# A change to a kernel

A Trainium2 kernel in raw Bass. Each change is traced through the code before it is run; then its result is given, and at the end why.

## The inputs

From the reference program:

~~~python
kernel_name = 'mk_xattn_seq_d2_seqx_r2_2a613f'
~~~

The reference program's inputs, by name, type and shape:

~~~text
x: float32 [2, 2048, 512]
ctx_1024: float32 [2, 77, 512]
mask_BxSxS2_ik0: int32 [2, 2048, 77]
L0_xattn_Wq: float32 [512, 512]
L0_xattn_bq: float32 [512]
L0_xattn_Wk: float32 [512, 512]
L0_xattn_bk: float32 [512]
L0_xattn_Wv: float32 [512, 512]
L0_xattn_bv: float32 [512]
L1_xattn_W_qkv: float32 [1536, 512]
L1_xattn_b_qkv: float32 [1536]
L1_xattn_W_o: float32 [512, 512]
L1_xattn_b_o: float32 [512]
L1_xattn_ln_gamma: float32 [512]
L1_xattn_ln_beta: float32 [512]
~~~

## The kernel

This version passes the check below. Parts that the changes do not touch are left out, as marked.

~~~python
from contextlib import ExitStack
import concourse.bass as bass
from concourse import mybir
F32 = mybir.dt.float32
F32R = mybir.dt.float32r
I32 = mybir.dt.int32
ALU = mybir.AluOpType
ACT = mybir.ActivationFunctionType
AX_X = mybir.AxisListType.X
BATCH, SEQ, DIM, KEYS = 2, 2048, 512, 77
HEADS = 16
HEAD_DIM = DIM // HEADS
P = 128
CH = DIM // P
GROUP_HEADS = P // HEAD_DIM
TILES = 4
BLOCK = TILES * P
BLOCKS = BATCH * SEQ // BLOCK
UNITS = BLOCKS * CH
GCOLS = GROUP_HEADS * KEYS
KC = 3
KROWS = -(-GCOLS // KC)
KSTART = [min(c * KROWS, GCOLS - KROWS) for c in range(KC)]
NEG = -1000000000.0
LN_EPS = 1e-05
SCALE = 1.0 / float(HEAD_DIM) ** 0.5
TURN = 2 * CH
FIRST = TURN
TURNS = 2
LOOP_END = FIRST + TURN * TURNS
SP_TURNS = 2
OUT_SHARE = [5, 5, 5, 8, 7, 8, 7, 3, 3, 3, 3, 3]
STEPS = UNITS + 6
def xattn_kernel(nc, xT, x, mask, ctxT, w0k, w0q, w0v, w1q, w1k, w1v, w1o, cols, rows, out):
    with ExitStack() as ctx:
        def sb(name, shape, dt=F32, stack=ctx):
            return stack.enter_context(nc.sbuf_tensor(name, shape, dt))
        def sem(name):
            return ctx.enter_context(nc.semaphore(name))
        with ExitStack() as prep:
            raw1 = sb("raw1", [P, CH, DIM], F32, prep)
            v1_h = sb("v1_h", [KEYS, BATCH, DIM], F32R, prep)
            v1_l = sb("v1_l", [KEYS, BATCH, DIM], F32R, prep)
            ctxT_sb = sb("ctxT_sb", [P, CH, BATCH * KEYS], F32, prep)
            v1T = sb("v1T", [P, CH, BATCH * KEYS], F32, prep)
            raw3 = sb("raw3", [P, CH, DIM], F32, prep)
            v0o = sb("v0o", [KEYS, BATCH, DIM], F32, prep)
            raw0 = sb("raw0", [P, CH, DIM], F32, prep)
            raw2 = sb("raw2", [P, CH, DIM], F32, prep)
            v0T = sb("v0T", [P, CH, BATCH * KEYS], F32, prep)
            k0T = sb("k0T", [P, CH, BATCH * KEYS], F32, prep)
            k1T = sb("k1T", [P, CH, BATCH * KEYS], F32, prep)
            bq0_wide = sb("bq0_wide", [P, CH, P], F32, prep)
            bo_sb = sb("bo_sb", [P, DIM], F32, prep)
        ct_h = sb("ct_h", [P, 2, CH, BLOCK], F32R)
        ct_l = sb("ct_l", [P, 2, CH, BLOCK], F32R)
        pt_h = sb("pt_h", [KROWS, KC, BLOCK], F32R)
        pt_l = sb("pt_l", [KROWS, KC, BLOCK], F32R)
        prob = sb("prob", [P, 2, TILES, GCOLS])
        y = sb("y", [P, TILES, DIM])
        wq_h = sb("wq_h", [P, CH, DIM], F32R)
        wq_l = sb("wq_l", [P, CH, DIM], F32R)
        wo_h = sb("wo_h", [P, CH, DIM], F32R)
        wo_l = sb("wo_l", [P, CH, DIM], F32R)
# ... lines 65 to 68 left out
        v0_h = sb("v0_h", [KEYS, BATCH, DIM], F32R)
        v0_l = sb("v0_l", [KEYS, BATCH, DIM], F32R)
# ... lines 71 to 75 left out
        rows_sb = sb("rows_sb", [P, 2, DIM])
# ... lines 77 to 87 left out
        p0_h = sb("p0_h", [KEYS, 2, BLOCK], F32R)
        p0_l = sb("p0_l", [KEYS, 2, BLOCK], F32R)
# ... lines 90 to 94 left out
        bn6 = sb("bn6", [P, TILES, 6])
        both = sb("both", [P, TILES, 3])
        diff = sb("diff", [P, TILES])
        within = sb("within", [P, TILES])
        between = sb("between", [P, TILES])
        ve = sb("ve", [P, TILES])
        rs = sb("rs", [P, TILES])
        nb = sb("nb", [P, TILES])
        bank = [ctx.enter_context(nc.psum_tensor(f"bank{n}", [P, 512], F32)) for n in range(8)]
        ps_q, ps_s, ps_t, ps_pv, ps_out, ps_0 = bank[0], bank[1:3], bank[3:5], bank[5], bank[6], bank[7]
        ld_ctx, ld_cols, ld_rows = sem("ld_ctx"), sem("ld_cols"), sem("ld_rows")
        ld_w0k, ld_w0q, ld_w0v, ld_w1q = [sem("ld_w0k0"), sem("ld_w0k1")], [sem("ld_w0q0"), sem("ld_w0q1")], sem("ld_w0v"), sem("ld_w1q")
        ld_w1k, ld_w1v, ld_w1o = sem("ld_w1k"), sem("ld_w1v"), sem("ld_w1o")
        ld_xT, ld_mask, ld_bo = sem("ld_xT"), sem("ld_mask"), sem("ld_bo")
        ld_x = [sem(f"ld_x{t}") for t in range(TILES)]
        vd_placed = sem("vd_placed")
        stored = [sem(f"stored{t}") for t in range(TILES)]
        mm_k0T, mm_a0, mm_c0, mm_v0T = sem("mm_k0T"), sem("mm_a0"), sem("mm_c0"), sem("mm_v0T")
        mm_v0, mm_u, mm_k1T, mm_v1T, mm_v1 = sem("mm_v0"), sem("mm_u"), sem("mm_k1T"), sem("mm_v1T"), sem("mm_v1")
# ... lines 114 to 116 left out
        a0_ready, c0_ready, bq0_ready, u_ready, v0o_ready = sem("a0_ready"), sem("c0_ready"), sem("bq0_ready"), sem("u_ready"), sem("v0o_ready")
        v0_h_ready, v0_ready, kd_h_ready, kd_ready = sem("v0_h_ready"), sem("v0_ready"), sem("kd_h_ready"), sem("kd_ready")
        v1_ready, wq_ready, wo_ready = sem("v1_ready"), sem("wq_ready"), sem("wo_ready")
        ident_zero, ident_ready, kd_zero, vd_zero, const_ready = sem("ident_zero"), sem("ident_ready"), sem("kd_zero"), sem("vd_zero"), sem("const_ready")
        q_done, s_done, t_done, pv_done, out_done = sem("q_done"), sem("s_done"), sem("t_done"), sem("pv_done"), sem("out_done")
        l0_done, p0t_done = sem("l0_done"), sem("p0t_done")
        qh_ready, exp_done, pth_ready, cth_ready = sem("qh_ready"), sem("exp_done"), sem("pth_ready"), sem("cth_ready")
        xh_ready, exp0_done, p0h_ready, z_done = sem("xh_ready"), sem("exp0_done"), sem("p0h_ready"), sem("z_done")
        ql_ready, max_done, sum_done, rcp_done = sem("ql_ready"), sem("max_done"), sem("sum_done"), sem("rcp_done")
        ptl_ready, ctl_ready, y_done, bn_done, nb_done = sem("ptl_ready"), sem("ctl_ready"), sem("y_done"), sem("bn_done"), sem("nb_done")
        both_done, diff_done, within_done, between_done, var_done = sem("both_done"), sem("diff_done"), sem("within_done"), sem("between_done"), sem("var_done")
        neg0_done, kept0_done = sem("neg0_done"), sem("kept0_done")
        add0_done, sel0_done, max0_done, sub0_done = sem("add0_done"), sem("sel0_done"), sem("max0_done"), sem("sub0_done")
        sum0_done, rcp0_done, prob0_done, p0l_ready = sem("sum0_done"), sem("rcp0_done"), sem("prob0_done"), sem("p0l_ready")
        prob_done, xl_ready = sem("prob_done"), sem("xl_ready")
        rs_done, gamma_done, beta_done = sem("rs_done"), sem("gamma_done"), sem("beta_done")
        def units(i, k):
            return TURN * i + k
        def tiles(i, k, t):
            return TILES * TURN * i + TILES * k + t
        def chunks(i, k, c):
            return KC * TURN * i + KC * k + c
        def blocks(i, b):
            return 2 * i + b
        def wait(eng, semaphore, count):
            if not (type(count) is int and count <= 0):
                eng.wait_ge(semaphore, count)
        def unit_exists(i, k):
            return type(i) is not int or 0 <= k < UNITS
        def block_exists(i, b):
            return type(i) is not int or 0 <= b < BLOCKS
        def run(eng, step):
            for k in range(FIRST):
                step(0, k)
            with eng.Fori(0, TURNS) as i:
                for k in range(FIRST, FIRST + TURN):
                    step(i, k)
            for k in range(LOOP_END, STEPS):
                step(0, k)
        def part3(a_h, a_l, b_h, b_l):
            return ((a_h, b_h), (a_l, b_h), (a_h, b_l))
        def f32(ap):
            return ap.bitcast(F32)
        def wide(ap, n):
            return ap.unsqueeze(2).to_broadcast([ap.shape[0], ap.shape[1], n])
        block = ctx.enter_context(nc.Block())
        @block.sync
        def _(sp):
# ... lines 165 to 178 left out
            def next_inputs(i, b):
                if not block_exists(i, b + 1):
                    return
                j = i + (b + 1) // 2
                wait(sp, xl_ready, CH * blocks(i, b + 1))
                wait(sp, sel0_done, blocks(i, b + 1))
                sp.dma_start(x_raw[:].rearrange("p c t -> p (c t)"), xT[(b + 1) % 2, j]).then_inc(ld_xT, 16)
                sp.dma_start(mask_sb[:].rearrange("p t k -> p (t k)"), mask[(b + 1) % 2, j]).then_inc(ld_mask, 16)
            def load_rows(i, b, t):
                if not block_exists(i, b):
                    return
                wait(sp, stored[t], 16 * blocks(i, b))
                sp.dma_start(y[:, t, :], x[b % 2, TILES * (i + b // 2) + t]).then_inc(ld_x[t], 16)
            def store(i, b):
                if not block_exists(i, b):
                    return
                for t in range(TILES):
                    wait(sp, beta_done, TILES * blocks(i, b) + t + 1)
                    sp.dma_start(out[b % 2, i + b // 2, t], y[:, t, :]).then_inc(stored[t], 16)
                    if t > 0:
                        load_rows(i, b + 1, t - 1)
                load_rows(i, b + 1, TILES - 1)
            next_inputs(0, 0)
            sp.wait_ge(vd_zero, 2)
            for part, blocks_of, ready in ((v1_h, vd_h, v1_h_ready), (v1_l, vd_l, v1_ready)):
                sp.wait_ge(ready, BATCH)
                for c in range(KC):
                    done = KSTART[c] if c == 0 else KSTART[c - 1] + KROWS
                    while done < KSTART[c] + KROWS:
                        head, key = divmod(done, KEYS)
                        m = min(KEYS - key, KSTART[c] + KROWS - done)
                        r = done - KSTART[c]
                        own = slice(head * HEAD_DIM, (head + 1) * HEAD_DIM)
                        sp.dma_start(
                            f32(blocks_of[r:r + m]).rearrange("r b g c d -> r (b g) c d")[:, :, c, own],
                            f32(part[key:key + m]).rearrange("r b (g d) -> r (b g) d", d=P)[:, :, own],
                        ).then_inc(vd_placed, 16)
                        done += m
            sp.wait_ge(v0o_ready, BATCH)
            sp.wait_ge(kd_ready, GROUP_HEADS)
            for t in range(TILES):
                load_rows(0, 0, t)
            next_inputs(0, 1)
            with sp.Fori(0, SP_TURNS) as i:
                for b in (2, 3):
                    next_inputs(i, b)
                    store(i, b - 2)
            for b in range(2 + 2 * SP_TURNS, BLOCKS + 2):
                next_inputs(0, b)
                store(0, b - 2)
            for t in range(TILES):
                sp.wait_ge(stored[t], 16 * BLOCKS)
        @block.gpsimd
        def _(pool):
            def x_rest(i, b, c):
                if not block_exists(i, b):
                    return
                wait(pool, xh_ready, CH * blocks(i, b) + c + 1)
                nc.gpsimd.tensor_tensor(x_l[:, c], x_raw[:, c], f32(x_h[:, c]), ALU.subtract).then_inc(xl_ready, 1)
            nc.gpsimd.memset(ident[:], 0.0).then_inc(ident_zero, 1)
            pool.wait_ge(ident_zero, 1)
            nc.gpsimd.affine_select(out=ident[:], in_=ident[:], compare_op=ALU.not_equal, fill=1.0, base=0,
                                    pattern=[[-1, P]], channel_multiplier=1).then_inc(ident_ready, 1)
            nc.gpsimd.memset(minus_half[:], -0.5).then_inc(const_ready, 1)
            for part in (kd_h, kd_l):
                nc.gpsimd.memset(f32(part[:]), 0.0).then_inc(kd_zero, 1)
            for c in range(CH):
                x_rest(0, 0, c)
            for part in (vd_h, vd_l):
                nc.gpsimd.memset(f32(part[:]), 0.0).then_inc(vd_zero, 1)
            def wo_rest(c):
                pool.wait_ge(wo_h_ready, c + 1)
                nc.gpsimd.tensor_tensor(wo_l[:, c], raw3[:, c], f32(wo_h[:, c]), ALU.subtract).then_inc(wo_ready, 1)
            def scale_probs(i, k, t):
                if not unit_exists(i, k):
                    return
                wait(pool, rcp_done, tiles(i, k, t) + 1)
                ap = prob[:, k % 2, t].rearrange("p (h k) -> p h k", k=KEYS)
                nc.gpsimd.tensor_tensor(ap, ap, wide(rc[:, k % 2, t], KEYS), ALU.mult).then_inc(prob_done, 1)
            def root(i, b, h):
                if not block_exists(i, b):
                    return
                own = slice(2 * h, 2 * h + 2)
                wait(pool, var_done, 2 * blocks(i, b) + h + 1)
                nc.gpsimd.tensor_tensor(rs[:, own], ve[:, own], minus_half[:, own], ALU.pow).then_inc(rs_done, 1)
# ... lines 264 to 271 left out
            def step(i, k):
                g, b = k % CH, k // CH
                scale_probs(i, k - 1, 3)
                if type(i) is int and k == 1:
                    wo_rest(0)
                if g == 3:
                    x_rest(i, b + 1, 2)
                    x_rest(i, b + 1, 3)
                if g == 0:
                    affine(i, b - 2, 0)
                scale_probs(i, k, 0)
                if type(i) is int and k == 1:
                    wo_rest(1)
                if g == 1:
                    affine(i, b - 2, 2)
                scale_probs(i, k, 1)
                if type(i) is int and k == 1:
                    wo_rest(2)
                if g == 3:
                    root(i, b - 1, 0)
                if g == 0:
                    root(i, b - 2, 1)
                    affine(i, b - 2, 1)
                scale_probs(i, k, 2)
                if type(i) is int and k == 1:
                    wo_rest(3)
                if g == 2:
                    x_rest(i, b + 1, 0)
                    x_rest(i, b + 1, 1)
                if g == 1:
                    affine(i, b - 2, 3)
            pool.wait_ge(ld_rows, 16)
            pool.wait_ge(const_ready, 1)
            run(pool, step)
        @block.scalar
        def _(act):
            act.dma_start(cols_sb[:].rearrange("p a c -> p (a c)"), cols).then_inc(ld_cols, 16)
            act.dma_start(mask_sb[:].rearrange("p t k -> p (t k)"), mask[0, 0]).then_inc(ld_mask, 16)
            flat = rows.rearrange("(o n) -> o n", o=1)
            act.dma_start(bo_sb[:], flat[:, 2 * DIM:3 * DIM].to_broadcast([P, DIM])).then_inc(ld_bo, 16)
            act.dma_start(rows_sb[:].rearrange("p a d -> p (a d)"),
                          flat[:, 0:2 * DIM].to_broadcast([P, 2 * DIM])).then_inc(ld_rows, 16)
            def leave(banks, made, to, bias, ready, scale=1.0):
                for c in range(CH):
                    act.wait_ge(made, c // 2 + 1)
                    src = banks[c // 2][:, 0:2 * BATCH * KEYS].rearrange("p (e k) -> p e k", e=2)[:, c % 2]
                    nc.scalar.activation(to[:, c], src, ACT.Identity, bias=bias[:, c:c + 1], scale=scale).then_inc(ready, 1)
            def round_x(i, b, first, last):
                if not block_exists(i, b):
                    return
# ... lines 322 to 331 left out
            def round_p0(i, b):
                if not block_exists(i, b):
                    return
                wait(act, p0t_done, blocks(i, b) + 1)
                nc.scalar.activation(p0_h[:, b % 2], ps_0[0:KEYS, :], ACT.Copy).then_inc(p0h_ready, 1)
            def round_q(i, k):
                if not unit_exists(i, k):
                    return
                wait(act, q_done, units(i, k) + 1)
                nc.scalar.activation(q_h[:, k % 2], ps_q[:], ACT.Identity,
                                     bias=cols_sb[:, 3, k % CH:k % CH + 1]).then_inc(qh_ready, 1)
            act.wait_ge(ld_cols, 16)
            leave(bank[1:3], mm_k0T, k0T, cols_sb[:, 1], k0T_ready)
            round_x(0, 0, 0, CH)
            leave(bank[5:7], mm_v0T, v0T, cols_sb[:, 2], v0T_ready)
            exp0(0, 0)
            act.wait_ge(ld_w1q, 16)
            for c in range(CH):
                nc.scalar.activation(wq_h[:, c], raw2[:, c], ACT.Copy).then_inc(wq_h_ready, 1)
            act.wait_ge(bk1_ready, 1)
            leave(bank[1:3], mm_k1T, k1T, bk1_scaled, k1T_ready, scale=SCALE)
            for b in range(BATCH):
                act.wait_ge(mm_u, b + 1)
                nc.scalar.activation(u_h[:, b], bank[5 + b][0:KEYS, :], ACT.Copy).then_inc(u_h_ready, 1)
            round_p0(0, 0)
            round_q(0, 0)
            def exps(i, k, t):
                if not unit_exists(i, k):
                    return
                wait(act, max_done, tiles(i, k, t) + 1)
                for h in range(GROUP_HEADS):
                    own = slice(h * KEYS, (h + 1) * KEYS)
                    e = nc.scalar.activation(prob[:, k % 2, t, own], ps_s[t % 2][:, own], ACT.Exp, bias=mx[:, k % 2, t, h:h + 1])
                e.then_inc(exp_done, 1)
            def round_pt(i, k, c):
                if not unit_exists(i, k):
                    return
                wait(act, t_done, chunks(i, k, c) + 1)
                nc.scalar.activation(pt_h[:, c], ps_t[c % 2][0:KROWS, :], ACT.Copy).then_inc(pth_ready, 1)
            def round_ct(i, k):
                if not unit_exists(i, k):
                    return
                wait(act, pv_done, units(i, k) + 1)
                nc.scalar.activation(ct_h[:, k // CH % 2, k % CH], ps_pv[:], ACT.Copy).then_inc(cth_ready, 1)
            def normalise(i, b, t):
                if not block_exists(i, b):
                    return
                wait(act, nb_done, 2 * blocks(i, b) + t // 2 + 1)
                nc.scalar.activation(y[:, t], y[:, t], ACT.Identity, bias=nb[:, t:t + 1],
                                     scale=rs[:, t:t + 1]).then_inc(z_done, 1)
            def step(i, k):
                g, b = k % CH, k // CH
                round_pt(i, k - 2, 2)
                exps(i, k, 0)
                if g == 0:
                    normalise(i, b - 2, 1)
                if g == 3:
                    round_p0(i, b + 1)
                if g == 1:
                    normalise(i, b - 2, 2)
                exps(i, k, 1)
                round_ct(i, k - 2)
                if g == 1:
                    normalise(i, b - 2, 3)
                    exp0(i, b + 1)
                round_pt(i, k - 1, 0)
                if type(i) is int and k == 0:
                    leave(bank[5:7], mm_v1T, v1T, cols_sb[:, 5], v1T_ready)
                exps(i, k, 2)
                round_q(i, k + 1)
                if type(i) is int and k == 0:
                    for v in range(BATCH):
                        act.wait_ge(mm_v1, v + 1)
                        nc.scalar.activation(v1_h[:, v], bank[5 + v][0:KEYS, :], ACT.Copy).then_inc(v1_h_ready, 1)
                round_pt(i, k - 1, 1)
                if g == 2:
                    round_x(i, b + 1, 0, 2)
                exps(i, k, 3)
                if type(i) is int and k == 0:
                    act.wait_ge(ld_w1o, 16)
                    for c in range(CH):
                        nc.scalar.activation(wo_h[:, c], raw3[:, c], ACT.Copy).then_inc(wo_h_ready, 1)
                if g == 2:
                    round_x(i, b + 1, 2, CH)
                if g == 3:
                    normalise(i, b - 1, 0)
            run(act, step)
        @block.vector
        def _(dve):
            def layer0_scores(i, b):
                if not block_exists(i, b):
                    return
                n = blocks(i, b)
                v = slice(b % 2 * KEYS, (b % 2 + 1) * KEYS)
                wait(dve, l0_done, n + 1)
                nc.vector.tensor_tensor(m0[:], ps_0[:, 0:TILES * KEYS].rearrange("p (t k) -> p t k", k=KEYS),
                                        c0[:, v].unsqueeze(1).to_broadcast([P, TILES, KEYS]), ALU.add).then_inc(add0_done, 1)
                wait(dve, ld_mask, 16 * (n + 1))
                nc.vector.tensor_scalar(n0[:], mask_sb[:], 0.0, NEG, ALU.is_equal, ALU.mult).then_inc(neg0_done, 1)
                wait(dve, add0_done, n + 1)
                wait(dve, neg0_done, n + 1)
                nc.vector.scalar_tensor_tensor(out=m0[:], in0=n0[:], scalar=0.0, in1=m0[:],
                                               op0=ALU.is_equal, op1=ALU.mult).then_inc(kept0_done, 1)
                wait(dve, kept0_done, n + 1)
                nc.vector.tensor_tensor(m0[:], m0[:], n0[:], ALU.add).then_inc(sel0_done, 1)
            def layer0_shift(i, b):
                if not block_exists(i, b):
# ... lines 439 to 454 left out
            def p0_rest(i, b):
                if not block_exists(i, b):
                    return
                wait(dve, p0h_ready, blocks(i, b) + 1)
                nc.vector.tensor_tensor(p0_l[:, b % 2], ps_0[0:KEYS, :], f32(p0_h[:, b % 2]),
                                        ALU.subtract).then_inc(p0l_ready, 1)
            def q_rest(i, k):
# ... lines 462 to 464 left out
                nc.vector.scalar_tensor_tensor(out=q_l[:, k % 2], in0=ps_q[:], scalar=cols_sb[:, 3, k % CH:k % CH + 1],
                                               in1=f32(q_h[:, k % 2]), op0=ALU.add, op1=ALU.subtract).then_inc(ql_ready, 1)
            dve.wait_ge(ld_cols, 16)
            nc.vector.tensor_copy(bq0_wide[:], wide(cols_sb[:, 0], P)).then_inc(bq0_ready, 1)
            nc.vector.tensor_scalar(bk1_scaled[:], cols_sb[:, 4], SCALE, None, ALU.mult).then_inc(bk1_ready, 1)
            for h in range(2):
                dve.wait_ge(mm_a0, h + 1)
                nc.vector.tensor_copy(a0[:, 2 * h:2 * h + 2].rearrange("p c k -> p (c k)"),
                                      bank[3 + h][:, 0:2 * BATCH * KEYS]).then_inc(a0_ready, 1)
            dve.wait_ge(mm_c0, 1)
            nc.vector.tensor_copy(c0[:], ps_0[:, 0:BATCH * KEYS]).then_inc(c0_ready, 1)
# ... lines 476 to 478 left out
            for c in range(CH):
                dve.wait_ge(wq_h_ready, c + 1)
                nc.vector.tensor_tensor(wq_l[:, c], raw2[:, c], f32(wq_h[:, c]), ALU.subtract).then_inc(wq_ready, 1)
            layer0_probs(0, 0)
            dve.wait_ge(kd_zero, 2)
            dve.wait_ge(k1T_ready, CH)
            for h in range(GROUP_HEADS):
                own, at = slice(h * HEAD_DIM, (h + 1) * HEAD_DIM), slice(h * KEYS, (h + 1) * KEYS)
                nc.vector.tensor_copy(kd_h[own, :, :, at],
                                      k1T[own].rearrange("p c (b k) -> p b c k", b=BATCH)).then_inc(kd_h_ready, 1)
            for h in range(GROUP_HEADS):
                own, at = slice(h * HEAD_DIM, (h + 1) * HEAD_DIM), slice(h * KEYS, (h + 1) * KEYS)
                dve.wait_ge(kd_h_ready, h + 1)
                nc.vector.tensor_tensor(kd_l[own, :, :, at], k1T[own].rearrange("p c (b k) -> p b c k", b=BATCH),
                                        f32(kd_h[own, :, :, at]), ALU.subtract).then_inc(kd_ready, 1)
            for b in range(BATCH):
                dve.wait_ge(u_h_ready, b + 1)
                nc.vector.tensor_tensor(u_l[:, b], bank[5 + b][0:KEYS, :], f32(u_h[:, b]), ALU.subtract).then_inc(u_ready, 1)
            p0_rest(0, 0)
            dve.wait_ge(ld_bo, 16)
            for b in range(BATCH):
                dve.wait_ge(mm_v0, b + 1)
                nc.vector.tensor_tensor(v0o[:, b], bank[3 + b][0:KEYS, :], bo_sb[0:KEYS], ALU.add).then_inc(v0o_ready, 1)
            q_rest(0, 0)
            def largest(i, k, t):
                if not unit_exists(i, k):
                    return
                wait(dve, s_done, tiles(i, k, t) + 1)
                nc.vector.reduce_max(mx[:, k % 2, t], ps_s[t % 2][:, 0:GCOLS].rearrange("p (h k) -> p h k", k=KEYS),
                                     AX_X, negate=True).then_inc(max_done, 1)
            def inverse_sums(i, k, t):
                if not unit_exists(i, k):
                    return
                wait(dve, exp_done, tiles(i, k, t) + 1)
                nc.vector.reduce_sum(sm[:, k % 2, t], prob[:, k % 2, t].rearrange("p (h k) -> p h k", k=KEYS),
                                     AX_X).then_inc(sum_done, 1)
                wait(dve, sum_done, tiles(i, k, t) + 1)
                nc.vector.reciprocal(rc[:, k % 2, t], sm[:, k % 2, t]).then_inc(rcp_done, 1)
            def pt_rest(i, k, c):
                if not unit_exists(i, k):
                    return
                wait(dve, pth_ready, chunks(i, k, c) + 1)
                nc.vector.tensor_tensor(pt_l[:, c], ps_t[c % 2][0:KROWS, :], f32(pt_h[:, c]),
                                        ALU.subtract).then_inc(ptl_ready, 1)
            def ct_rest(i, k):
                if not unit_exists(i, k):
                    return
                wait(dve, cth_ready, units(i, k) + 1)
                nc.vector.tensor_tensor(ct_l[:, k // CH % 2, k % CH], ps_pv[:], f32(ct_h[:, k // CH % 2, k % CH]),
                                        ALU.subtract).then_inc(ctl_ready, 1)
            def residual(i, b, t):
                if not block_exists(i, b):
                    return
                m = TILES * blocks(i, b) + t
                wait(dve, out_done, m + 1)
                wait(dve, ld_x[t], 16 * (blocks(i, b) + 1))
                nc.vector.tensor_tensor(y[:, t], ps_out[:], y[:, t], ALU.add).then_inc(y_done, 1)
            def statistics(i, b, t):
                if not block_exists(i, b):
                    return
                m = TILES * blocks(i, b) + t
                wait(dve, y_done, m + 1)
                nc.vector.bn_stats(bn6[:, t], y[:, t]).then_inc(bn_done, 1)
            def variance(i, b, h):
                if not block_exists(i, b):
                    return
                n, own = 2 * blocks(i, b) + h, slice(2 * h, 2 * h + 2)
                wait(dve, bn_done, 2 * (n + 1))
                nc.vector.tensor_tensor(both[:, own], bn6[:, own, 0:3], bn6[:, own, 3:6], ALU.add).then_inc(both_done, 1)
                nc.vector.tensor_tensor(diff[:, own], bn6[:, own, 1], bn6[:, own, 4], ALU.subtract).then_inc(diff_done, 1)
                wait(dve, both_done, n + 1)
                nc.vector.tensor_scalar(within[:, own], both[:, own, 2], 1.0 / DIM, LN_EPS,
                                        ALU.mult, ALU.add).then_inc(within_done, 1)
                wait(dve, diff_done, n + 1)
                nc.vector.scalar_tensor_tensor(out=between[:, own], in0=diff[:, own], scalar=0.25, in1=diff[:, own],
                                               op0=ALU.mult, op1=ALU.mult).then_inc(between_done, 1)
                wait(dve, within_done, n + 1)
                wait(dve, between_done, n + 1)
                nc.vector.tensor_tensor(ve[:, own], within[:, own], between[:, own], ALU.add).then_inc(var_done, 1)
            def offset(i, b, h):
                if not block_exists(i, b):
                    return
                own = slice(2 * h, 2 * h + 2)
                wait(dve, rs_done, 2 * blocks(i, b) + h + 1)
                nc.vector.scalar_tensor_tensor(out=nb[:, own], in0=both[:, own, 1], scalar=-0.5, in1=rs[:, own],
                                               op0=ALU.mult, op1=ALU.mult).then_inc(nb_done, 1)
            def step(i, k):
                g, b = k % CH, k // CH
                largest(i, k, 0)
                if g == 0:
                    residual(i, b - 2, 3)
                inverse_sums(i, k - 1, 3)
                pt_rest(i, k - 2, 2)
                if g == 0:
                    statistics(i, b - 2, 3)
                if g == 1:
                    layer0_scores(i, b + 1)
                largest(i, k, 1)
                if g == 2:
                    residual(i, b - 1, 1)
                inverse_sums(i, k, 0)
                if type(i) is int and k == 0:
                    for v in range(BATCH):
                        dve.wait_ge(v0o_ready, v + 1)
                        nc.vector.tensor_copy(v0_h[:, v], v0o[:, v]).then_inc(v0_h_ready, 1)
                    for v in range(BATCH):
                        dve.wait_ge(v0_h_ready, v + 1)
                        nc.vector.tensor_tensor(v0_l[:, v], v0o[:, v], f32(v0_h[:, v]), ALU.subtract).then_inc(v0_ready, 1)
                if g == 0:
                    variance(i, b - 2, 1)
                if g == 1:
                    layer0_shift(i, b + 1)
                if g == 2:
                    statistics(i, b - 1, 1)
                if g == 3:
                    p0_rest(i, b + 1)
                largest(i, k, 2)
                inverse_sums(i, k, 1)
                ct_rest(i, k - 2)
                pt_rest(i, k - 1, 0)
                if g == 1:
                    layer0_probs(i, b + 1)
                if g == 2:
                    variance(i, b - 1, 0)
                if g == 3:
                    offset(i, b - 1, 0)
                if g == 1:
                    residual(i, b - 1, 0)
                if g == 2:
                    residual(i, b - 1, 2)
                q_rest(i, k + 1)
                largest(i, k, 3)
                if type(i) is int and k == 0:
                    for v in range(BATCH):
                        dve.wait_ge(v1_h_ready, v + 1)
                        nc.vector.tensor_tensor(v1_l[:, v], bank[5 + v][0:KEYS, :], f32(v1_h[:, v]), ALU.subtract).then_inc(v1_ready, 1)
                inverse_sums(i, k, 2)
                pt_rest(i, k - 1, 1)
                if g == 0:
                    offset(i, b - 2, 1)
                if g == 1:
                    statistics(i, b - 1, 0)
                if g == 2:
                    statistics(i, b - 1, 2)
            run(dve, step)
        @block.tensor
        def _(pe):
            def project(banks, weights, moving, made, loaded):
                for e in range(CH):
                    if e % 2 == 0:
                        pe.wait_ge(loaded[e // 2], 16)
                    for c in range(CH):
                        mm = nc.tensor.matmul(banks[e // 2][:, (e % 2) * BATCH * KEYS:(e % 2 + 1) * BATCH * KEYS],
                                              weights[:, c, e * P:(e + 1) * P], moving[:, c],
                                              start=(c == 0), stop=(c == CH - 1))
                    if e % 2:
                        mm.then_inc(made, 1)
            def to_rows(banks, src, made):
                for b in range(BATCH):
                    for e in range(CH):
                        mm = nc.tensor.transpose(banks[b][0:KEYS, e * P:(e + 1) * P],
                                                 src[:, e, b * KEYS:(b + 1) * KEYS], ident[:])
                    mm.then_inc(made, 1)
            def layer0(i, b, t):
                if not block_exists(i, b):
                    return
                if t == 0:
                    wait(pe, ld_xT, 16 * (blocks(i, b) + 1))
                    wait(pe, p0l_ready, blocks(i, b))
                for c in range(CH):
                    mm = nc.tensor.matmul(ps_0[:, t * KEYS:(t + 1) * KEYS], x_raw[:, c, t * P:(t + 1) * P],
                                          a0[:, c, b % 2 * KEYS:(b % 2 + 1) * KEYS],
                                          start=(c == 0), stop=(c == CH - 1))
                if t == TILES - 1:
                    mm.then_inc(l0_done, 1)
            def transpose0(i, b):
                if not block_exists(i, b):
                    return
                wait(pe, prob0_done, blocks(i, b) + 1)
                for t in range(TILES):
                    mm = nc.tensor.transpose(ps_0[0:KEYS, t * P:(t + 1) * P], e0[:, t], ident[:])
                mm.then_inc(p0t_done, 1)
            def query(i, k, first, last):
                if not unit_exists(i, k):
                    return
                b, g = k // CH, k % CH
                own = slice(g * P, (g + 1) * P)
                if first == 0:
                    wait(pe, ql_ready, units(i, k))
                for m in range(first, last):
                    if m < 2 * CH:
                        c = m // 2
                        if g == 0 and m % 2 == 0:
                            wait(pe, xh_ready, CH * blocks(i, b) + c + 1)
                        w, v = (wq_h, wq_l)[m % 2][:, c, own], x_h[:, c]
                    elif m < 3 * CH:
                        c = m - 2 * CH
                        if g == 0:
                            wait(pe, xl_ready, CH * blocks(i, b) + c + 1)
                        w, v = wq_h[:, c, own], x_l[:, c]
                    else:
                        if g == 0 and m == 3 * CH:
                            wait(pe, p0l_ready, blocks(i, b) + 1)
                        w, v = part3(u_h[:, b % 2, own], u_l[:, b % 2, own], p0_h[:, b % 2], p0_l[:, b % 2])[m - 3 * CH]
                    mm = nc.tensor.matmul(ps_q[:], w, v, start=(m == 0), stop=(m == 3 * CH + 2))
                if last == 3 * CH + 3:
                    mm.then_inc(q_done, 1)
            def scores(i, k, t):
                if not unit_exists(i, k):
                    return
                b, g = k // CH, k % CH
                if t == 0:
                    wait(pe, ql_ready, units(i, k) + 1)
                wait(pe, exp_done, tiles(i, k, t) - 1)
                own = slice(t * P, (t + 1) * P)
                for m, (w, v) in enumerate(part3(q_h[:, k % 2, own], q_l[:, k % 2, own], kd_h[:, b % 2, g], kd_l[:, b % 2, g])):
                    mm = nc.tensor.matmul(ps_s[t % 2][:, 0:GCOLS], w, v, start=(m == 0), stop=(m == 2))
                mm.then_inc(s_done, 1)
            def transposes(i, k, c):
                if not unit_exists(i, k):
                    return
                if c == 0:
                    wait(pe, prob_done, tiles(i, k, TILES))
                wait(pe, ptl_ready, chunks(i, k, c) - (0, 2, 1)[c])
                for t in range(TILES):
                    mm = nc.tensor.transpose(ps_t[c % 2][0:KROWS, t * P:(t + 1) * P],
                                             prob[:, k % 2, t, KSTART[c]:KSTART[c] + KROWS], ident[:])
                mm.then_inc(t_done, 1)
            def context(i, k, c):
                if not unit_exists(i, k):
                    return
                b, g = k // CH, k % CH
                if c == 0:
                    wait(pe, ctl_ready, units(i, k))
                wait(pe, ptl_ready, chunks(i, k, c) + 1)
                for m, (w, v) in enumerate(part3(vd_h[:, b % 2, g, c], vd_l[:, b % 2, g, c], pt_h[:, c], pt_l[:, c])):
                    mm = nc.tensor.matmul(ps_pv[:], w, v, start=(c == 0 and m == 0), stop=(c == KC - 1 and m == 2))
                if c == KC - 1:
                    mm.then_inc(pv_done, 1)
            def output(i, b, first, last):
                if not block_exists(i, b):
                    return
                for n in range(first, last):
                    t, m = divmod(n, 3 * CH + 3)
                    own = slice(t * P, (t + 1) * P)
                    if m == 0:
                        wait(pe, y_done, TILES * blocks(i, b) + t)
                    if m < 3:
                        w, v = part3(p0_h[:, b % 2, own], p0_l[:, b % 2, own], v0_h[:, b % 2], v0_l[:, b % 2])[m]
                    else:
                        c = m // 3 - 1
                        if t == 0 and m == 3 * CH:
                            wait(pe, ctl_ready, CH * (blocks(i, b) + 1))
                        w, v = part3(ct_h[:, b % 2, c, own], ct_l[:, b % 2, c, own], wo_h[:, c], wo_l[:, c])[m % 3]
                    mm = nc.tensor.matmul(ps_out[:], w, v, start=(m == 0), stop=(m == 3 * CH + 2))
                    if m == 3 * CH + 2:
                        mm.then_inc(out_done, 1)
            pe.wait_ge(ld_ctx, 16)
            project(bank[1:3], raw0, ctxT_sb, mm_k0T, ld_w0k)
            pe.wait_ge(k0T_ready, CH)
            project(bank[3:5], raw1, k0T, mm_a0, ld_w0q)
            pe.wait_ge(bq0_ready, 1)
            for c in range(CH):
                mm = nc.tensor.matmul(ps_0[:, 0:BATCH * KEYS], bq0_wide[:, c], k0T[:, c], start=(c == 0), stop=(c == CH - 1))
            mm.then_inc(mm_c0, 1)
            project(bank[5:7], raw3, ctxT_sb, mm_v0T, [ld_w0v, ld_w0v])
            pe.wait_ge(a0_ready, 2)
            pe.wait_ge(c0_ready, 1)
            for t in range(TILES):
                layer0(0, 0, t)
            project(bank[1:3], raw0, ctxT_sb, mm_k1T, [ld_w1k, ld_w1k])
            pe.wait_ge(v0T_ready, CH)
            pe.wait_ge(ident_ready, 1)
            to_rows(bank[3:5], v0T, mm_v0)
            pe.wait_ge(ld_w1q, 16)
            for b in range(BATCH):
                for c in range(CH):
                    mm = nc.tensor.matmul(bank[5 + b][0:KEYS, :], v0T[:, c, b * KEYS:(b + 1) * KEYS], raw2[:, c],
                                          start=(c == 0), stop=(c == CH - 1))
                mm.then_inc(mm_u, 1)
            transpose0(0, 0)
            pe.wait_ge(wq_ready, CH)
            query(0, 0, 0, 3 * CH)
            pe.wait_ge(u_ready, BATCH)
            query(0, 0, 3 * CH, 3 * CH + 3)
            pe.wait_ge(kd_ready, GROUP_HEADS)
            def step(i, k):
                g, b = k % CH, k // CH
                def part(t):
                    if g == 0:
                        layer0(i, b + 1, t)
                    else:
                        s = TILES * (g - 1) + t
                        output(i, b - 1, sum(OUT_SHARE[:s]), sum(OUT_SHARE[:s + 1]))
                if type(i) is int and k == CH + 1:
                    pe.wait_ge(v0_ready, BATCH)
                    pe.wait_ge(wo_ready, CH)
                scores(i, k, 0)
                query(i, k + 1, 0, 5)
                context(i, k - 2, 1)
                part(0)
                scores(i, k, 1)
                context(i, k - 2, 2)
                query(i, k + 1, 5, 10)
                transposes(i, k - 1, 0)
                if type(i) is int and k == 0:
                    project(bank[5:7], raw1, ctxT_sb, mm_v1T, [ld_w1v, ld_w1v])
                part(1)
                scores(i, k, 2)
                query(i, k + 1, 10, 15)
                transposes(i, k - 1, 1)
                part(2)
                if type(i) is int and k == 0:
                    pe.wait_ge(v1T_ready, CH)
                    to_rows(bank[5:7], v1T, mm_v1)
                scores(i, k, 3)
                transposes(i, k - 1, 2)
                if type(i) is int and k == 1:
                    pe.wait_ge(vd_placed, 16 * 12)
                context(i, k - 1, 0)
                part(3)
                if g == 2:
                    transpose0(i, b + 1)
            run(pe, step)
def kernel(**inputs):
    import numpy as np
    import concourse.bacc as bacc
    from concourse.bass_utils import run_bass_kernel_spmd
    def arr(name):
        return np.asarray(inputs[name])
    x, ctx, mask = arr("x"), arr("ctx_1024"), arr("mask_BxSxS2_ik0")
    w_qkv, b_qkv = arr("L1_xattn_W_qkv"), arr("L1_xattn_b_qkv")
    nj = SEQ // BLOCK
    by_channel = [arr("L0_xattn_bq"), arr("L0_xattn_bk"), arr("L0_xattn_bv"), b_qkv[:DIM], b_qkv[DIM:2 * DIM], b_qkv[2 * DIM:]]
# ... lines 813 to 824 left out
    aps = {n[3:]: nc.dram_tensor(n, a.shape, mybir.dt.from_np(a.dtype), kind="ExternalInput").ap() for n, a in arrays.items()}
    out = nc.dram_tensor("out_0", (BATCH, SEQ, DIM), F32, kind="ExternalOutput").ap()
# ... lines 827 to 831 left out
~~~

## The check

Each version is built for the chip and then run in the instruction-level simulator with its race detector on. The run must end, and the outputs must be finite and agree with the reference within bounds. A version can fail by a data race, a semaphore race, a deadlock, NaN or inf, wrong values, a read of memory that it has not written, or a refusal by the build. The simulator fills memory that was never written with NaN and refuses most reads of bytes that still belong to an earlier tile.

## Change 1, to the kernel above

~~~diff
--- before.py
+++ after.py
@@ -30,7 +30,8 @@
 LOOP_END = FIRST + TURN * TURNS
 SP_TURNS = 2
 OUT_SHARE = [5, 5, 5, 8, 7, 8, 7, 3, 3, 3, 3, 3]
-STEPS = UNITS + 6
+STEPS = UNITS + 2
+LAST = BLOCKS - 1
 def xattn_kernel(nc, xT, x, mask, ctxT, w0k, w0q, w0v, w1q, w1k, w1v, w1o, cols, rows, out):
     with ExitStack() as ctx:
         def sb(name, shape, dt=F32, stack=ctx):
@@ -43,15 +44,16 @@
             v1_l = sb("v1_l", [KEYS, BATCH, DIM], F32R, prep)
             ctxT_sb = sb("ctxT_sb", [P, CH, BATCH * KEYS], F32, prep)
             v1T = sb("v1T", [P, CH, BATCH * KEYS], F32, prep)
+            v0T = sb("v0T", [P, CH, BATCH * KEYS], F32, prep)
             raw3 = sb("raw3", [P, CH, DIM], F32, prep)
             v0o = sb("v0o", [KEYS, BATCH, DIM], F32, prep)
             raw0 = sb("raw0", [P, CH, DIM], F32, prep)
-            raw2 = sb("raw2", [P, CH, DIM], F32, prep)
-            v0T = sb("v0T", [P, CH, BATCH * KEYS], F32, prep)
             k0T = sb("k0T", [P, CH, BATCH * KEYS], F32, prep)
             k1T = sb("k1T", [P, CH, BATCH * KEYS], F32, prep)
             bq0_wide = sb("bq0_wide", [P, CH, P], F32, prep)
             bo_sb = sb("bo_sb", [P, DIM], F32, prep)
+            sb("unused", [P, 424], F32, prep)
+            raw2 = sb("raw2", [P, CH, DIM], F32, prep)
         ct_h = sb("ct_h", [P, 2, CH, BLOCK], F32R)
         ct_l = sb("ct_l", [P, 2, CH, BLOCK], F32R)
         pt_h = sb("pt_h", [KROWS, KC, BLOCK], F32R)
@@ -101,6 +103,7 @@
         rs = sb("rs", [P, TILES])
         nb = sb("nb", [P, TILES])
         bank = [ctx.enter_context(nc.psum_tensor(f"bank{n}", [P, 512], F32)) for n in range(8)]
+        last_out = [bank[7], bank[1], bank[2], bank[6]]
         ps_q, ps_s, ps_t, ps_pv, ps_out, ps_0 = bank[0], bank[1:3], bank[3:5], bank[5], bank[6], bank[7]
         ld_ctx, ld_cols, ld_rows = sem("ld_ctx"), sem("ld_cols"), sem("ld_rows")
         ld_w0k, ld_w0q, ld_w0v, ld_w1q = [sem("ld_w0k0"), sem("ld_w0k1")], [sem("ld_w0q0"), sem("ld_w0q1")], sem("ld_w0v"), sem("ld_w1q")
@@ -124,6 +127,7 @@
         xh_ready, exp0_done, p0h_ready, z_done = sem("xh_ready"), sem("exp0_done"), sem("p0h_ready"), sem("z_done")
         ql_ready, max_done, sum_done, rcp_done = sem("ql_ready"), sem("max_done"), sem("sum_done"), sem("rcp_done")
         ptl_ready, ctl_ready, y_done, bn_done, nb_done = sem("ptl_ready"), sem("ctl_ready"), sem("y_done"), sem("bn_done"), sem("nb_done")
+        last_gamma_done, last_beta_done = sem("last_gamma_done"), sem("last_beta_done")
         both_done, diff_done, within_done, between_done, var_done = sem("both_done"), sem("diff_done"), sem("within_done"), sem("between_done"), sem("var_done")
         neg0_done, kept0_done = sem("neg0_done"), sem("kept0_done")
         add0_done, sel0_done, max0_done, sub0_done = sem("add0_done"), sem("sel0_done"), sem("max0_done"), sem("sub0_done")
@@ -214,8 +218,8 @@
                             f32(part[key:key + m]).rearrange("r b (g d) -> r (b g) d", d=P)[:, :, own],
                         ).then_inc(vd_placed, 16)
                         done += m
-            sp.wait_ge(v0o_ready, BATCH)
-            sp.wait_ge(kd_ready, GROUP_HEADS)
+            sp.wait_ge(mm_u, BATCH)
+            sp.wait_ge(wq_ready, CH)
             for t in range(TILES):
                 load_rows(0, 0, t)
             next_inputs(0, 1)
@@ -223,9 +227,13 @@
                 for b in (2, 3):
                     next_inputs(i, b)
                     store(i, b - 2)
-            for b in range(2 + 2 * SP_TURNS, BLOCKS + 2):
+            for b in range(2 + 2 * SP_TURNS, BLOCKS + 1):
                 next_inputs(0, b)
                 store(0, b - 2)
+            for t, (semaphore, count) in enumerate(((beta_done, TILES * LAST + 1), (last_beta_done, 1),
+                                                    (beta_done, TILES * LAST + 2), (last_beta_done, 2))):
+                sp.wait_ge(semaphore, count)
+                sp.dma_start(out[LAST % 2, LAST // 2, t], y[:, t, :]).then_inc(stored[t], 16)
             for t in range(TILES):
                 sp.wait_ge(stored[t], 16 * BLOCKS)
         @block.gpsimd
@@ -303,6 +311,14 @@
             pool.wait_ge(ld_rows, 16)
             pool.wait_ge(const_ready, 1)
             run(pool, step)
+            root(0, LAST, 0)
+            root(0, LAST, 1)
+            for n, t in enumerate((0, 2)):
+                m = TILES * LAST
+                pool.wait_ge(z_done, m + t + 1)
+                nc.gpsimd.tensor_tensor(y[:, t], y[:, t], rows_sb[:, 0], ALU.mult).then_inc(gamma_done, 1)
+                pool.wait_ge(gamma_done, m + n + 1)
+                nc.gpsimd.tensor_tensor(y[:, t], y[:, t], rows_sb[:, 1], ALU.add).then_inc(beta_done, 1)
         @block.scalar
         def _(act):
             act.dma_start(cols_sb[:].rearrange("p a c -> p (a c)"), cols).then_inc(ld_cols, 16)
@@ -350,9 +366,10 @@
                 nc.scalar.activation(wq_h[:, c], raw2[:, c], ACT.Copy).then_inc(wq_h_ready, 1)
             act.wait_ge(bk1_ready, 1)
             leave(bank[1:3], mm_k1T, k1T, bk1_scaled, k1T_ready, scale=SCALE)
-            for b in range(BATCH):
+            def round_u(b):
                 act.wait_ge(mm_u, b + 1)
                 nc.scalar.activation(u_h[:, b], bank[5 + b][0:KEYS, :], ACT.Copy).then_inc(u_h_ready, 1)
+            round_u(0)
             round_p0(0, 0)
             round_q(0, 0)
             def exps(i, k, t):
@@ -383,6 +400,8 @@
                 g, b = k % CH, k // CH
                 round_pt(i, k - 2, 2)
                 exps(i, k, 0)
+                if type(i) is int and k == 0:
+                    round_u(1)
                 if g == 0:
                     normalise(i, b - 2, 1)
                 if g == 3:
@@ -416,6 +435,8 @@
                 if g == 3:
                     normalise(i, b - 1, 0)
             run(act, step)
+            for t in range(TILES):
+                normalise(0, LAST, t)
         @block.vector
         def _(dve):
             def layer0_scores(i, b):
@@ -491,9 +512,10 @@
                 dve.wait_ge(kd_h_ready, h + 1)
                 nc.vector.tensor_tensor(kd_l[own, :, :, at], k1T[own].rearrange("p c (b k) -> p b c k", b=BATCH),
                                         f32(kd_h[own, :, :, at]), ALU.subtract).then_inc(kd_ready, 1)
-            for b in range(BATCH):
+            def u_rest(b):
                 dve.wait_ge(u_h_ready, b + 1)
                 nc.vector.tensor_tensor(u_l[:, b], bank[5 + b][0:KEYS, :], f32(u_h[:, b]), ALU.subtract).then_inc(u_ready, 1)
+            u_rest(0)
             p0_rest(0, 0)
             dve.wait_ge(ld_bo, 16)
             for b in range(BATCH):
@@ -532,7 +554,8 @@
                 m = TILES * blocks(i, b) + t
                 wait(dve, out_done, m + 1)
                 wait(dve, ld_x[t], 16 * (blocks(i, b) + 1))
-                nc.vector.tensor_tensor(y[:, t], ps_out[:], y[:, t], ALU.add).then_inc(y_done, 1)
+                ps = last_out[t] if type(i) is int and b == LAST else ps_out
+                nc.vector.tensor_tensor(y[:, t], ps[:], y[:, t], ALU.add).then_inc(y_done, 1)
             def statistics(i, b, t):
                 if not block_exists(i, b):
                     return
@@ -565,6 +588,8 @@
             def step(i, k):
                 g, b = k % CH, k // CH
                 largest(i, k, 0)
+                if type(i) is int and k == 0:
+                    u_rest(1)
                 if g == 0:
                     residual(i, b - 2, 3)
                 inverse_sums(i, k - 1, 3)
@@ -602,7 +627,7 @@
                     variance(i, b - 1, 0)
                 if g == 3:
                     offset(i, b - 1, 0)
-                if g == 1:
+                if g == 1 and b <= LAST:
                     residual(i, b - 1, 0)
                 if g == 2:
                     residual(i, b - 1, 2)
@@ -616,11 +641,27 @@
                 pt_rest(i, k - 1, 1)
                 if g == 0:
                     offset(i, b - 2, 1)
-                if g == 1:
+                if g == 1 and b <= LAST:
                     statistics(i, b - 1, 0)
                 if g == 2:
                     statistics(i, b - 1, 2)
+            def last_affine(t, n):
+                dve.wait_ge(z_done, TILES * LAST + t + 1)
+                nc.vector.tensor_tensor(y[:, t], y[:, t], rows_sb[:, 0], ALU.mult).then_inc(last_gamma_done, 1)
+                dve.wait_ge(last_gamma_done, n + 1)
+                nc.vector.tensor_tensor(y[:, t], y[:, t], rows_sb[:, 1], ALU.add).then_inc(last_beta_done, 1)
             run(dve, step)
+            for h in range(2):
+                for t in (2 * h, 2 * h + 1):
+                    residual(0, LAST, t)
+                if h == 1:
+                    offset(0, LAST, 0)
+                for t in (2 * h, 2 * h + 1):
+                    statistics(0, LAST, t)
+                variance(0, LAST, h)
+            last_affine(1, 0)
+            offset(0, LAST, 1)
+            last_affine(3, 1)
         @block.tensor
         def _(pe):
             def project(banks, weights, moving, made, loaded):
@@ -733,6 +774,20 @@
                     mm = nc.tensor.matmul(ps_out[:], w, v, start=(m == 0), stop=(m == 3 * CH + 2))
                     if m == 3 * CH + 2:
                         mm.then_inc(out_done, 1)
+            def last_output(first, last, tiles_of=range(TILES)):
+                wait(pe, ctl_ready, CH * LAST + last)
+                for t in tiles_of:
+                    own = slice(t * P, (t + 1) * P)
+                    if first == 0:
+                        if last_out[t] is ps_out:
+                            wait(pe, y_done, TILES * LAST)
+                        for m, (w, v) in enumerate(part3(p0_h[:, LAST % 2, own], p0_l[:, LAST % 2, own], v0_h[:, LAST % 2], v0_l[:, LAST % 2])):
+                            nc.tensor.matmul(last_out[t][:], w, v, start=(m == 0), stop=False)
+                    for c in range(first, last):
+                        for m, (w, v) in enumerate(part3(ct_h[:, LAST % 2, c, own], ct_l[:, LAST % 2, c, own], wo_h[:, c], wo_l[:, c])):
+                            mm = nc.tensor.matmul(last_out[t][:], w, v, start=False, stop=(c == CH - 1 and m == 2))
+                    if last == CH:
+                        mm.then_inc(out_done, 1)
             pe.wait_ge(ld_ctx, 16)
             project(bank[1:3], raw0, ctxT_sb, mm_k0T, ld_w0k)
             pe.wait_ge(k0T_ready, CH)
@@ -751,21 +806,29 @@
             pe.wait_ge(ident_ready, 1)
             to_rows(bank[3:5], v0T, mm_v0)
             pe.wait_ge(ld_w1q, 16)
-            for b in range(BATCH):
-                for c in range(CH):
+            def fold(b, first, last):
+                for c in range(first, last):
                     mm = nc.tensor.matmul(bank[5 + b][0:KEYS, :], v0T[:, c, b * KEYS:(b + 1) * KEYS], raw2[:, c],
                                           start=(c == 0), stop=(c == CH - 1))
-                mm.then_inc(mm_u, 1)
+                if last == CH:
+                    mm.then_inc(mm_u, 1)
+            fold(0, 0, CH)
             transpose0(0, 0)
             pe.wait_ge(wq_ready, CH)
             query(0, 0, 0, 3 * CH)
-            pe.wait_ge(u_ready, BATCH)
+            pe.wait_ge(u_ready, 1)
             query(0, 0, 3 * CH, 3 * CH + 3)
+            fold(1, 0, 2)
             pe.wait_ge(kd_ready, GROUP_HEADS)
             def step(i, k):
                 g, b = k % CH, k // CH
                 def part(t):
-                    if g == 0:
+                    if type(i) is int and b == LAST + 1:
+                        if g == 0:
+                            last_output(0, 2, [t])
+                        elif t == 0:
+                            last_output(2, 3)
+                    elif g == 0:
                         layer0(i, b + 1, t)
                     else:
                         s = TILES * (g - 1) + t
@@ -774,6 +837,8 @@
                     pe.wait_ge(v0_ready, BATCH)
                     pe.wait_ge(wo_ready, CH)
                 scores(i, k, 0)
+                if type(i) is int and k == 0:
+                    fold(1, 2, CH)
                 query(i, k + 1, 0, 5)
                 context(i, k - 2, 1)
                 part(0)
@@ -782,6 +847,7 @@
                 query(i, k + 1, 5, 10)
                 transposes(i, k - 1, 0)
                 if type(i) is int and k == 0:
+                    pe.wait_ge(u_ready, BATCH)
                     project(bank[5:7], raw1, ctxT_sb, mm_v1T, [ld_w1v, ld_w1v])
                 part(1)
                 scores(i, k, 2)
@@ -800,6 +866,7 @@
                 if g == 2:
                     transpose0(i, b + 1)
             run(pe, step)
+            last_output(3, CH)
 def kernel(**inputs):
     import numpy as np
     import concourse.bacc as bacc
~~~

### Trace

1. Diff, hunk by hunk.
 - Constants: `STEPS = UNITS + 2` and `LAST = BLOCKS - 1` (7).
 - Prep tensors: `v0T` moves up after `v1T`. `raw2` moves to the end, behind `sb("unused", [P, 424], F32, prep)`.
 - PSUM: `last_out` names banks 7, 1, 2, 6.
 - New semaphores `last_gamma_done` and `last_beta_done`.
 - SP: the waits before `load_rows(0, 0, t)` become `mm_u` >= 2 and `wq_ready` >= 4. The store loop is one shorter, and the last block is stored explicitly.
 - Pool: `root` for the last block, affine for tiles 0 and 2.
 - ACT: `round_u(1)` moves into step 0; normalise of the last block follows `run`.
 - DVE: `u_rest(1)` moves into step 0. `residual` picks `last_out`. The last block gets a tail with `last_affine` on tiles 1 and 3.
 - PE: `last_output` is added. `fold` splits the second half of the `mm_u` work around step 0, and `u_ready` is waited in two stages.

2. Placement of the prep tensors, in bytes per partition. The `with ExitStack() as prep` block closes before `ct_h` is allocated, so the main tensors reuse the same bytes from the same base.
 The new prep order gives:
 - raw1 0–8192, v1_h –12288, v1_l –16384
 - ctxT_sb (4·154·4 = 2464) –18848, v1T –21312, v0T –23776
 - raw3 –31968, v0o –36064, raw0 –44256
 - k0T –46720, k1T –49184, bq0_wide –51232, bo_sb –53280
 - unused (424·4 = 1696) –54976
 - raw2 54976–63168.

3. The main tensors:
 - ct_h 0–16384, ct_l –32768
 - pt_h (3·512·4) –38912, pt_l –45056
 - prob (2·4·308·4 = 9856) –54912
 - y (8192) –63104
 - wq_h 63104–71296.
 All these sizes are multiples of 128, and every prep size is a multiple of 32. Rounding prep to 64 or 128 would only push `raw2` higher.

4. Does `raw2` stay inside `y`? It starts 64 bytes after `y` starts and has the same 8192 bytes, so its last 64 bytes, 63104–63168, lie in `wq_h`. In elements, `raw2[:, 3, 496:512]` is the same memory as `wq_h[:, 0, 0:16]`. In the old order `raw2` was at 44256–52448, clear of `wq_h`.

5. Who touches those bytes? ACT runs `act.wait_ge(ld_w1q, 16)`, then for c = 0 `nc.scalar.activation(wq_h[:, c], raw2[:, c], ACT.Copy)`, which writes `wq_h[:, 0, 0:16]`. PE runs `pe.wait_ge(ld_w1q, 16)` and then `fold(0, 0, CH)`, whose c = 3 matmul reads `raw2[:, c]` over all 512 columns, overwritten ones included.

6. Does any wait order the two? ACT first waits on `mm_u` in `round_u(0)`, after all four `wq_h` writes. PE first waits on `wq_ready` after `fold(0, 0, CH)` and `transpose0(0, 0)`. Through `exp0`, partly unseen, ACT may depend on the layer-0 scores (`l0_done`), but PE issues those before the fold, so that route does not cover the fold's read. Waiting on the common load orders neither after the other. The Trainium architecture page says engines run in parallel and synchronize only through semaphores. This is a data race between an ACT write and a PE read.

7. Further effects of the same bytes. ACT's own c = 3 copy reads `raw2[:, 3, 496:512]` after its c = 0 write. Those 16 columns then hold rounded columns 0–15 of chunk 0, so `wq_h[:, 3, 496:512]` is wrong; DVE's `wq_l[:, 3]` subtraction and `fold(1, 2, CH)` read the same bytes. The values would be wrong too, even if the fold happened to run first.

8. Remaining aliases. `v0T` (21312–23776) lies in `ct_l` chunks 2 and 3 of even blocks. The first write there is for unit 2 in step 4, long after `fold(1, 2, CH)` in step 0, through `pv_done`. `k1T` lies in prob slot 0, first written by `exps(0, 0)`; that needs `s_done`, and PE's scores follow `pe.wait_ge(kd_ready, GROUP_HEADS)`. `y` over `raw2` is guarded on SP by `mm_u` >= 2 and `wq_ready` >= 4. `v0o` overlaps `pt_h`. `round_pt(0, 0)` depends on `rcp_done` 4, which DVE produces in step 1 after the `v0_l` reads.

9. Can the split fold deadlock? PE issues `scores(0, 0, 0)`, then `fold(1, 2, CH)`, reaching `mm_u` 2. ACT, after `exps(0, 0, 0)`, runs `round_u(1)`. DVE, after `largest(0, 0, 0)`, runs `u_rest(1)`. PE waits `u_ready` >= 2 only later, before reusing banks 5 and 6. No cycle appears.

10. The tail. At k = 32, `part(0)` writes bank 7; the block-7 `query` earlier waited for `p0l_ready` 8, so its readers have finished. `part(1)` writes bank 1 and `part(2)` bank 2, after `transposes(31, 0)` waited for `prob_done` of all four tiles, which follow all their exps. Bank 6 waits `y_done` >= 28, reached by `residual(6, 3)` in that step. `last_output(3, CH)` increments `out_done` once per tile, reaching 32. DVE's `rows_sb` read follows `z_done`, which depends through `nb_done` and `rs_done` on Pool's `ld_rows` wait. These close.

11. Weighing. The unordered overlap between ACT's `wq_h[:, 0]` write and PE's fold of `raw2[:, 3]` is present on every schedule and comes early in the preparation, before any output is compared. Wrong query weights follow from the same 64 bytes but show only at the end. The forecast is a data race in SBUF, with wrong values as the second possibility.

Verdict before the run: it fails with a data race (chance of passing: 6 in 100).

### Result

The version read memory that it had not written, or went out of bounds.

~~~text
RuntimeError: Attempt to read data for sbuf tensor raw2 (id: 20) accessed memory that's potentially conflicting with
  - wq_h (line 38, 
~~~

## Trying a fix

Step 4 of the trace found this: `raw2` at 54976–63168 passes the end of `y` at 63104 by 64 bytes, into the `wq_h` that the message names; the message is cut after `line 38`. The pad of 424 floats is 16 too many. The repair must end `raw2` by 63104.

~~~diff
--- before.py
+++ after.py
@@ -53,5 +53,5 @@
             bq0_wide = sb("bq0_wide", [P, CH, P], F32, prep)
             bo_sb = sb("bo_sb", [P, DIM], F32, prep)
-            sb("unused", [P, 424], F32, prep)
+            sb("unused", [P, 408], F32, prep)
             raw2 = sb("raw2", [P, CH, DIM], F32, prep)
         ct_h = sb("ct_h", [P, 2, CH, BLOCK], F32R)
~~~

With 408 floats the pad takes 1632 bytes, so `raw2` becomes 54912–63104, exactly `y`, whose loads wait for `mm_u` 2 and `wq_ready` 4. It no longer touches `wq_h`, and no other prep tensor moves. The fit has no slack: it rests on placement in steps of at most 32 bytes. A fault in the tail, or one resting on left-out lines, could still show, but the recounted aliases and waits close, so a pass is likely. Chance of passing: 90 in 100.

The patched version passed the check.

The run confirms that a pad of 408 floats leaves no fault that the check finds; the patched version was not run on a chip. The patch cures the overlap: `raw2` now ends at 63104, where `wq_h` starts. It adds no wait, and change 1 gives up only 16 floats of filler per partition. The printed code shows no second place to mend.

## Why change 1 failed

The rule comes from the check and its message: most reads made through one tensor are refused where the bytes by then belong to another. The message does not name the reading instruction. ACT's own copy at c = 3 is a likely one, since it follows the c = 0 write in program order; PE's `fold(0, 0, CH)` is another.

Before the change no wait protected these lines, and none was needed: the old order kept all of `raw2` below the start of `wq_h`. By the code a chip would be harmed too: DVE's `wq_l[:, 3]` subtraction waits for all four `wq_h` writes and then reads the overwritten `raw2`. That is not run.

The trace in hindsight. Steps 2 to 5 found the overlap with the right bytes and the right pair of tensors. Step 11 went wrong: it ranked the unordered pair of step 6 first and put "wrong values as the second possibility".

Step 7 already held the deciding fact, "ACT's own c = 3 copy reads `raw2[:, 3, 496:512]` after its c = 0 write", but filed it only under wrong values. It assumed without checking that a read of overwritten bytes would show only when outputs are compared. The stated check lists such a read as a fault of its own: the simulator "refuses most reads of bytes that still belong to an earlier tile". ACT's loop over c, and DVE's `dve.wait_ge(wq_h_ready, c + 1)` before its read, place such reads after the overwrite on every schedule. Whether PE's read in `fold(0, 0, CH)` comes after the overwrite depends on which engine arrives first. So the read fault belonged in the forecast beside it.

Step 4 misplaces the old `raw2`. In the old order `v0T` came after `raw2`, so `raw2` was at 41792–49984, not 44256–52448. It was clear of `wq_h` all the same.

Step 8 is incomplete on `v0o`: at 31968–36064 it also covers the last 800 bytes of `ct_l`, which ends at 32768.

The race and the wrong values come from the same 64 bytes, so the patched version has neither.

To carry over. When a change shifts tensors that share bytes with later ones, add up both layouts; where they overlap, look first for a read that program order or a wait puts after the other tensor's write, since this check can report a read of overwritten bytes itself, as it did here, rather than a race or wrong output.
